# A change to a kernel

A Trainium2 kernel in raw Bass. Each change is traced through the code before it is run; then its result is given, and at the end why.

## The inputs

From the reference program:

~~~python
kernel_name = 'mk_adj_preln_d2_adj_r2_103d2d'
_drawn_inputs = setup_inputs
def setup_inputs(seed: int=0):
    np.random.seed(seed)
    _w = jnp.asarray
    def _rec_inputs():
        import jax
        import jax.numpy as jnp
        _gk = jax.random.key(seed)
        x = -0.000929 + 1 * jax.random.normal(jax.random.fold_in(_gk, 1), (4096, 128), jnp.float32)
        _w = (1.0 + jnp.arange(4096, dtype=jnp.float32)) ** (-0.5)
        _w = _w / _w.mean()
        _pij = jnp.clip(0.000976562 * _w[:, None] * _w[None, :], 0.0, 1.0)
        _a = jax.random.uniform(jax.random.fold_in(_gk, 2), (4096, 4096)) < _pij
        _a = jnp.logical_or(_a, jnp.eye(4096, dtype=bool))
        _af = _a.astype(jnp.float32)
        adj = _af
        return (x, adj)
    x, adj = _rec_inputs()
    def _L0_gnn_setup():
        import jax, jax.numpy as jnp
        import numpy as np
        N = 4096
        D = 128
        EDGE_P = 0.005
        key = jax.random.key(seed)
        kx, ka, kb = jax.random.split(key, 3)
        x = jax.random.normal(kx, (N, D), dtype=jnp.float32)
        adj = (jax.random.uniform(ka, (N, N)) < EDGE_P).astype(jnp.float32)
        adj = jnp.maximum(adj, jnp.eye(N, dtype=jnp.float32))
        beta = jax.random.uniform(kb, (1,), dtype=jnp.float32)
        return {'x': x, 'adj': adj, 'beta': beta}
    _L0_gnn_all = _L0_gnn_setup()
    _L0_gnn_in = {k: v for k, v in _L0_gnn_all.items() if k in ('beta',)}
    del _L0_gnn_all
    def _L1_gnn_setup():
        import jax, jax.numpy as jnp
        import numpy as np
        key = jax.random.key(seed)
        k1, k2, k3, k4 = jax.random.split(key, 4)
        n, in_dim, out_dim = (8192, 128, 128)
        h = jax.random.normal(k1, (n, in_dim), dtype=jnp.float32)
        adj = jax.random.uniform(k2, (n, n), dtype=jnp.float32)
        W_self = jax.random.normal(k3, (in_dim, out_dim), dtype=jnp.float32) * (1.0 / np.sqrt(in_dim))
        W_neigh = jax.random.normal(k4, (in_dim, out_dim), dtype=jnp.float32) * (1.0 / np.sqrt(in_dim))
        return {'h': h, 'adj': adj, 'W_self': W_self, 'W_neigh': W_neigh}
    _L1_gnn_all = _L1_gnn_setup()
    _L1_gnn_in = {k: v for k, v in _L1_gnn_all.items() if k in ('W_self', 'W_neigh')}
    del _L1_gnn_all
    return {'x': x, 'adj': adj, 'L0_gnn_beta': _L0_gnn_in['beta'], 'L1_gnn_W_self': _L1_gnn_in['W_self'], 'L1_gnn_W_neigh': _L1_gnn_in['W_neigh']}
def setup_inputs(seed=0):
    import zlib
    import numpy as np
    out = dict(_drawn_inputs(seed))
    spreads = {}
    factors = {}
    for name, (base, spread) in spreads.items():
        noise = np.random.default_rng([zlib.crc32(name.encode()), seed]).standard_normal(out[name].shape)
        drawn = base * np.exp(spread * noise) if base else spread * noise
        out[name] = jnp.asarray(drawn.astype(out[name].dtype))
    for name, factor in factors.items():
        out[name] = (out[name] * factor).astype(out[name].dtype)
    return out
~~~

## The kernel

This version passes the check below. Parts that the changes do not touch are left out, as marked.

~~~python
import concourse.bass as bass
from concourse import mybir
from contextlib import ExitStack
def gnn_program(nc, x_in, adj_in, beta_in, w_self_in, w_neigh_in, out):
    fp32, fp16, bf16, fp8 = mybir.dt.float32, mybir.dt.float16, mybir.dt.bfloat16, mybir.dt.float8e4
    u8 = mybir.dt.uint8
    ALU, ACT = mybir.AluOpType, mybir.ActivationFunctionType
    N, D = x_in.shape
    P = 128
    T = N // P
    ROWS = 512
    TPS = ROWS // P
    NS = N // ROWS
    PAIRS = T // 2
    PIECES = PAIRS // 2
    PW = 4 * P
    UNROLL = 4
    WS = 1024.0
    HS = 256.0
    CREDIT_ADJ = 3
    E_BITS = 14
    LN2 = 0.6931471805599453
    MASK = 2.0 ** 30
    EPS = 1e-5
    FP8_ONE, FP8_MINUS_ONE = 0x38, 0xB8
    TW = 2 * D + 1
    XP = 4
    TX = T // XP
# ... lines 29 to 32 left out
    with ctx:
        def sb(name, shape, dt):
            return ctx.enter_context(nc.sbuf_tensor(name, shape, dt))
        def sem(name):
            return ctx.enter_context(nc.semaphore(name))
# ... lines 38 to 50 left out
        ps = ctx.enter_context(nc.psum_tensor("ps", [P, 8, 512], fp32))
# ... lines 52 to 54 left out
        def early(count, dt):
            size = count * (2 if dt == fp16 else 4)
            ap = adj_t[:, room[0]:room[0] + size].bitcast(dt)
            room[0] += size
            return ap
# ... lines 60 to 72 left out
        def late(count, dt):
            size = count * (2 if dt == fp16 else 4) // 4
            ap = stage[:, room2[0]:room2[0] + size]
            room2[0] += size
            return ap if dt == fp32 else ap.bitcast(dt)
        w_in = late(2 * D, fp32)
        w_hi, w_lo = late(2 * D, fp16), late(2 * D, fp16)
# ... lines 80 to 94 left out
        rden = small[:, 20:24]
        stats2 = small[:, 24:30]
        mv2 = small[:, 30:32]
        mean2 = scales2[:, 0:T]
        var2 = scales2[:, T:2 * T]
        def agg_bank(g):
            return 4 * ((g + 1) % 2)
        def post_bank(g):
            return agg_bank(g) if g < NS - 1 else agg_bank(g + 1)
        def transpose_bank(g):
            return 4 + g if g < 4 else g - 4
        def tab(t, lo=0, hi=TW):
            return table[:, t * TW + lo:t * TW + hi]
        tab_v = table[:, :].rearrange("p (t w) -> p t w", w=TW)
        acc_v = acc_sb[:, :].rearrange("p (t w) -> p t w", w=TW)
        s_x = [sem(f"x_loaded{i}") for i in range(XP)]
        s_beta = sem("beta_loaded")
        s_w = sem("weights_loaded")
        s_stage = [sem(f"stage_loaded{i}") for i in range(2)]
# ... lines 114 to 130 left out
        s_ulo = sem("unit_lo_ready")
        s_hh = sem("table_high_by_gpsimd")
        s_hh_act = sem("table_high_by_scalar")
        s_tab = sem("table_ready")
        s_adjm1 = sem("adjm1_ready")
# ... lines 136 to 144 left out
        s_den = sem("denominator_step")
        s_rows = sem("rows_step")
        s_pool_waited = sem("pool_waited")
        s_dve_waited = sem("dve_waited")
# ... lines 149 to 154 left out
        s_ident2 = sem("ident2_ready")
        s_agg = sem("agg_ready")
        s_aggden = sem("agg_step")
        s_neigh = sem("neigh_ready")
        s_wsplit = sem("weights_split")
        s_post_t = sem("post_transposed")
        s_post_c = sem("post_copied")
        s_post_m = sem("post_multiplied")
        s_res = sem("result_ready")
        RS = 8
        CREDIT = 2
        ONE = 1
        block = ctx.enter_context(nc.Block())
        @block.sync
        def _(sp):
            sp.dma_start(beta, beta_in.partition_broadcast(P)).then_inc(s_beta, 16)
            for i in range(XP):
                sp.dma_start(x_sb[:, i * TX * D:(i + 1) * TX * D].rearrange("p (t d) -> p t d", d=D),
                             x_v[:, TX * i:TX * (i + 1), :]).then_inc(s_x[i], 16)
            with sp.Fori(0, NS) as s:
                with sp.Fori(0, PIECES // 2) as q:
                    for i in range(2):
                        sp.wait_ge(s_adjm1, s * PAIRS + q * 4 + (2 * i - 4 + 2 + CREDIT_ADJ))
                        sp.dma_start(stage[:, i * TPS * PW:(i + 1) * TPS * PW].rearrange("p (t c) -> p t c", c=PW),
                                     adj_v[:, bass.ds(s * TPS, TPS), bass.ds(q * 2 * PW + i * PW, PW)]
                                     ).then_inc(s_stage[i], 16)
            sp.wait_ge(s_adjm1, NS * PAIRS + CREDIT_ADJ)
            sp.dma_start(w_in[:, 0:D], w_neigh_in).then_inc(s_w, 16)
            sp.dma_start(w_in[:, D:2 * D], w_self_in).then_inc(s_w, 16)
            for g in range(NS - 1):
                sp.wait_ge(s_res, g + 1)
                sp.dma_start(out_v[:, g * TPS:(g + 1) * TPS, :],
                             x_sb[:, g * ROWS:(g + 1) * ROWS].rearrange("p (t d) -> p t d", d=D)).then_inc(s_out, 16)
            for a, b in ((T - TPS, T - 1), (T - 1, T)):
                sp.wait_ge(s_res, NS - 1 + b - (T - TPS))
                sp.dma_start(out_v[:, a:b, :], x_sb[:, a * D:b * D].rearrange("p (t d) -> p t d", d=D)).then_inc(s_out, 16)
            sp.wait_ge(s_out, 16 * (NS + 1))
        @block.gpsimd
        def _(pool):
            pool.memset(c_scale, HS).then_inc(s_first, 1)
            pool.memset(c_minus, -1.0).then_inc(s_first, 1)
            pool.memset(neg_half, -0.5).then_inc(s_first, 1)
            pool.memset(ident, 0.0).then_inc(s_ident, 1)
            pool.memset(ones_w, 1.0).then_inc(s_first, 1)
            pool.memset(tab_v[:, :, 2 * D:TW], 1.0).then_inc(s_first, 1)
            pool.wait_ge(s_ident, 1)
            pool.affine_select(out=ident, in_=ident, compare_op=ALU.not_equal, fill=1.0, base=0,
                               pattern=[[-1, P]], channel_multiplier=1).then_inc(s_ident, 1)
            pool.wait_ge(s_first, 3)
            hv = h_f.rearrange("p (t d) -> p t d", d=D)
            def high_parts(g):
                pool.wait_ge(s_h, (g + 1) * TPS)
                pool.tensor_copy(tab_v[:, g * TPS:(g + 1) * TPS, D:2 * D], hv[:, g * TPS:(g + 1) * TPS, :]).then_inc(s_hh, 1)
            def low_parts(g):
                a, b = g * TPS, (g + 1) * TPS
                if g < 2:
                    pool.wait_ge(s_hh, g + 1)
                else:
                    pool.wait_ge(s_hh_act, g - 1)
                pool.tensor_tensor(tab_v[:, a:b, 0:D], hv[:, a:b, :], tab_v[:, a:b, D:2 * D], ALU.subtract
                                   ).then_inc(s_tab, 1)
            def inverse_std(i):
                part = slice(i * TX, (i + 1) * TX)
                pool.wait_ge(s_var, i + 1)
                pool.tensor_tensor(rstd[:, part], var_e[:, part], neg_half, ALU.pow).then_inc(s_rstd, 1)
            def inverse_norm(i):
                part = slice(i * TX, (i + 1) * TX)
                pool.wait_ge(s_norm2, i + 1)
                pool.tensor_tensor(rnorm[:, part], norm2_g[:, part], neg_half, ALU.pow).then_inc(s_rnorm, 1)
# ... lines 224 to 230 left out
            for t in range(TPS):
                pool.tensor_scalar(u_f[:, t * D:(t + 1) * D], h_f[:, t * D:(t + 1) * D], rnorm[:, t:t + 1], HS,
                                   ALU.mult, ALU.mult).then_inc(s_unit_p, 1)
            for i in range(2, XP):
                inverse_norm(i)
            def convert(u):
                slot, half = u // 2, u % 2
                src = stage[:, slot * TPS * PW:(slot + 1) * TPS * PW].rearrange("p (t c) -> p t c", c=PW)
                dst = adjm1b[:, half * TPS * 2 * P:(half + 1) * TPS * 2 * P].rearrange("p (t c) -> p t c", c=2 * P)
                pool.tensor_scalar(dst, src[:, :, half * 2 * P:(half + 1) * 2 * P], -FP8_MINUS_ONE, FP8_MINUS_ONE,
                                   ALU.mult, ALU.add).then_inc(s_adjm1, 1)
            def scales_of_x2(s):
                var, mean = var2[:, s * TPS:(s + 1) * TPS], mean2[:, s * TPS:(s + 1) * TPS]
                at = s * 3
                pool.wait_ge(s_var2, (s + 1) * TPS)
                pool.tensor_tensor(var, var, neg_half[:, 0:TPS], ALU.pow).then_inc(s_pool2, 1)
                pool.wait_ge(s_pool2, at + 1)
                pool.tensor_tensor(var, var, c_scale, ALU.mult).then_inc(s_pool2, 1)
                pool.wait_ge(s_pool2, at + 2)
                pool.tensor_tensor(mean, mean, var, ALU.mult).then_inc(s_pool2, 1)
                pool.wait_ge(s_pool2, at + 3)
                pool.tensor_tensor(mean, mean, c_minus, ALU.mult).then_inc(s_rs2, 1)
            for n in range(PAIRS):
                if n % 2 == 0:
                    pool.wait_ge(s_stage[n // 2 % 2], (n // UNROLL + 1) * 16)
                if n >= 2:
                    pool.wait_ge(s_scores, n - 1 + CREDIT)
                convert(n % UNROLL)
                if n == 1:
                    high_parts(0)
                    low_parts(0)
                    high_parts(1)
                    low_parts(1)
                elif n % 2 == 0 and 4 <= n + 2 < PAIRS:
                    low_parts(n // 2 + 1)
            for s in range(1, NS):
                with pool.Fori(0, PAIRS // UNROLL) as k:
                    for u in range(UNROLL):
                        if u % 2 == 0:
                            pool.wait_ge(s_stage[u // 2], (k + (s * (PIECES // 2) + 1)) * 16)
                        pool.wait_ge(s_scores, k * UNROLL + (s * PAIRS + u - 1 + CREDIT))
                        pool.sem_inc(s_pool_waited, 1)
                        convert(u)
                if s >= 2:
# ... lines 275 to 283 left out
        def _(act):
            act.preload_act_table(ACT.Exp)
            def unit_high(g):
                act.wait_ge(s_tp, g + 1)
                act.activation(unit_t[:, g * ROWS:(g + 1) * ROWS], ps[:, transpose_bank(g), :], ACT.Copy
                               ).then_inc(s_uhi, 1)
            for i in range(XP):
                act.wait_ge(s_scales, i + 1)
                for t in range(i * TX, (i + 1) * TX):
                    act.activation(h_f[:, t * D:(t + 1) * D], x_sb[:, t * D:(t + 1) * D], ACT.Relu,
                                   bias=bias_h[:, t:t + 1], scale=scale_h[:, t:t + 1]).then_inc(s_h, 1)
            act.wait_ge(s_rnorm_s, 1)
            act.wait_ge(s_h, T)
            for t in range(TPS, 2 * TPS):
                act.activation(u_f[:, t * D:(t + 1) * D], h_f[:, t * D:(t + 1) * D], ACT.Copy,
                               scale=rnorm_s[:, t:t + 1]).then_inc(s_unit_a, 1)
            hv = h_f.rearrange("p (t d) -> p t d", d=D)
            def table_high(g):
                act.activation(tab_v[:, g * TPS:(g + 1) * TPS, D:2 * D], hv[:, g * TPS:(g + 1) * TPS, :], ACT.Copy
                               ).then_inc(s_hh_act, 1)
            for g in range(0, NS, 2):
                unit_high(g)
                unit_high(g + 1)
                if g + 2 < NS:
                    table_high(g + 2)
                    table_high(g + 3)
            def evacuate(s):
                act.wait_ge(s_pvlo, s * PAIRS + CREDIT)
                act.wait_ge(s_rows, s * (TPS * RS) + ONE)
                act.activation(acc_v[:, 2:TPS, :], ps[:, 2:TPS, 0:TW], ACT.Copy).then_inc(s_evac_a, 1)
            def exps(s, k, evacuated):
                for u in range(UNROLL):
                    n = s * PAIRS + k * UNROLL + u
                    bank = 4 + 2 * (u % 2)
                    hi = e_hi[:, (u % 2) * 2 * ROWS:(u % 2 + 1) * 2 * ROWS]
                    sc = ps[:, bank:bank + 2, :].rearrange("p a b -> p (a b)")
                    if u == 1 and evacuated:
                        evacuate(s)
                    act.wait_ge(s_scores, n + 1 + CREDIT)
                    act.wait_ge(s_pvhi, n - 1 + CREDIT)
                    act.wait_ge(s_adjt, n - 1 + CREDIT)
                    act.activation(hi, sc, ACT.Exp, bias=exp_bias, scale=exp_scale).then_inc(s_ehi, 1)
                    act.activation(sc, sc, ACT.Exp, bias=exp_bias, scale=exp_scale).then_inc(s_exp, 1)
            with act.Fori(0, PAIRS // UNROLL) as k:
                exps(0, k, False)
            with act.Fori(1, NS) as s:
                exps(s, 0, True)
                with act.Fori(1, PAIRS // UNROLL) as k:
                    exps(s, k, False)
            for t in range(T):
                if t == TPS:
                    evacuate(NS)
                if t % TPS == 0:
                    act.wait_ge(s_rs2, t // TPS + 1)
                act.activation(h2_f[:, t * D:(t + 1) * D], x_sb[:, t * D:(t + 1) * D], ACT.Relu,
                               bias=mean2[:, t:t + 1], scale=var2[:, t:t + 1]).then_inc(s_h2, 1)
            for g in range(NS):
                b0 = post_bank(g)
                if g >= 1:
                    act.wait_ge(s_post_m, g)
                for i in range(2 if g < NS - 1 else 1):
                    act.wait_ge(s_post_t, 2 * g + i + 1)
                    act.activation(parts_t[:, i * 2 * ROWS:(i + 1) * 2 * ROWS], ps[:, b0 + i, :].bitcast(fp16), ACT.Copy
                                   ).then_inc(s_post_c, 1)
            for t in range(TPS):
                own = slice(t * P, (t + 1) * P)
                act.wait_ge(s_post_t, 2 * NS + t)
                act.activation(parts_t[:, 2 * ROWS:4 * ROWS].rearrange("p (a c) -> p a c", a=2)[:, :, own],
                               ps[:, post_bank(NS - 1) + 1, :].bitcast(fp16).rearrange("p (a c) -> p a c", a=2)[:, :, own],
                               ACT.Copy).then_inc(s_post_c, 1)
        @block.vector
        def _(dve):
            steps = [0]
            def then(ins):
                steps[0] += 1
                ins.then_inc(s_step, 1)
                dve.wait_ge(s_step, steps[0])
            mv_v = mv.rearrange("p (t c) -> p t c", c=2)
            def variances(i):
                dve.wait_ge(s_x[i], 16)
                for t in range(i * TX, (i + 1) * TX):
                    last = dve.bn_stats(stats[:, t * 6:(t + 1) * 6], x_sb[:, t * D:(t + 1) * D])
                then(last)
                for t in range(i * TX, (i + 1) * TX):
                    last = dve.bn_aggr(mv[:, t * 2:(t + 1) * 2], stats[:, t * 6:(t + 1) * 6])
                then(last)
                dve.tensor_scalar(var_e[:, i * TX:(i + 1) * TX], mv_v[:, i * TX:(i + 1) * TX, 1], EPS, None,
                                  ALU.add).then_inc(s_var, 1)
            def scales(i):
                part = slice(i * TX, (i + 1) * TX)
                dve.wait_ge(s_rstd, i + 1)
                then(dve.tensor_scalar(scale_h[:, part], rstd[:, part], HS, None, ALU.mult))
                dve.scalar_tensor_tensor(bias_h[:, part], mv_v[:, part, 0], -1.0, scale_h[:, part],
                                         ALU.mult, ALU.mult).then_inc(s_scales, 1)
            def norms(i):
                part = slice(i * TX, (i + 1) * TX)
                for t in range(i * TX, (i + 1) * TX):
                    dve.wait_ge(s_h, t + 1)
                    last = dve.tensor_tensor_reduce(
                        out=u_f[:, t * D:(t + 1) * D], in0=h_f[:, t * D:(t + 1) * D], in1=h_f[:, t * D:(t + 1) * D],
                        scale=1.0, scalar=0.0, op0=ALU.mult, op1=ALU.add, accum_out=norm2[:, t:t + 1])
                then(last)
                dve.tensor_scalar(norm2_g[:, part], norm2[:, part], 1e-20, None, ALU.max).then_inc(s_norm2, 1)
            def units(i):
                dve.wait_ge(s_rnorm, i + 1)
                for t in range(i * TX, (i + 1) * TX):
                    dve.tensor_scalar(u_f[:, t * D:(t + 1) * D], h_f[:, t * D:(t + 1) * D], rnorm[:, t:t + 1], HS,
                                      ALU.mult, ALU.mult).then_inc(s_unit, 1)
            def unit_low(g):
                dve.wait_ge(s_uhi, g + 1)
                dve.tensor_tensor(unit_t[:, N + g * ROWS:N + (g + 1) * ROWS], ps[:, transpose_bank(g), :],
                                  unit_t[:, g * ROWS:(g + 1) * ROWS], ALU.subtract).then_inc(s_ulo, 1)
# ... lines 396 to 411 left out
            dve.wait_ge(s_ident, 2)
            dve.tensor_scalar(mask_id[:, :], ident, b_inv, MASK * HS * HS, ALU.mult, ALU.mult).then_inc(s_maskid, 1)
            variances(0)
            variances(1)
# ... lines 416 to 423 left out
            dve.wait_ge(s_rnorm, 1)
            dve.tensor_scalar(rnorm_s, rnorm[:, 0:TX], HS, None, ALU.mult).then_inc(s_rnorm_s, 1)
            norms(2)
            units(1)
# ... lines 428 to 436 left out
            def finish_rows(step, done, x_row, acc, at, mean_dst, var_dst):
                def after(i):
                    dve.wait_ge(s_rows, at + i + ONE)
                ne, den, r = no_edge[:, 0:1], den_s[:, 0:1], rden[:, 0:1]
                if step == 0:
                    dve.wait_ge(s_evac_v, done + ONE)
                    dve.wait_ge(s_evac_a, done + ONE)
                    dve.tensor_scalar(ne, acc(2 * D, 1), 0.0, None, ALU.is_equal).then_inc(s_rows, 1)
                    after(1)
                    dve.scalar_tensor_tensor(den, acc(2 * D, 1), HS, ne, ALU.mult, ALU.add).then_inc(s_rows, 1)
                    after(2)
                    dve.reciprocal(r, den).then_inc(s_rows, 1)
                if step == 1:
                    after(3)
                    dve.scalar_tensor_tensor(x_row, acc(0, D), r, x_row, ALU.mult, ALU.add).then_inc(s_rows, 1)
                if step == 2:
                    after(4)
                    dve.scalar_tensor_tensor(x_row, acc(D, D), r, x_row, ALU.mult, ALU.add).then_inc(s_rows, 1)
                    after(5)
                    dve.scalar_tensor_tensor(x_row, mean_h[:, :], ne, x_row, ALU.mult, ALU.add).then_inc(s_rows, 1)
                if step == 3:
                    after(6)
                    dve.sem_inc(s_dve_waited, 1)
                    dve.bn_stats(stats2, x_row).then_inc(s_rows, 1)
                    after(7)
                    dve.sem_inc(s_dve_waited, 1)
                    dve.bn_aggr(mv2, stats2).then_inc(s_rows, 1)
                    after(8)
                    dve.tensor_copy(mean_dst, mv2[:, 0:1])
                    dve.tensor_scalar(var_dst, mv2[:, 1:2], EPS, None, ALU.add).then_inc(s_var2, 1)
            def transposed_edges(at, slot, pairs_before):
                dve.wait_ge(s_ehi, pairs_before + 1)
                dve.tensor_scalar(adj_tb[:, at], e_hi[:, slot * 2 * ROWS:(slot + 1) * 2 * ROWS], 0.0, FP8_ONE,
                                  ALU.is_gt, ALU.mult).then_inc(s_adjt, 1)
            h2_v = h2_f.rearrange("p (t d) -> p t d", d=D)
            def second_table(g):
                a, b = g * TPS, (g + 1) * TPS
                dve.wait_ge(s_h2, (g + 1) * TPS)
                dve.tensor_copy(tab_v[:, a:b, D:2 * D], h2_v[:, a:b, :]).then_inc(s_hh2, 1)
                dve.wait_ge(s_hh2, g + 1)
                dve.tensor_tensor(tab_v[:, a:b, 0:D], h2_v[:, a:b, :], tab_v[:, a:b, D:2 * D], ALU.subtract
                                  ).then_inc(s_tab2, 1)
# ... lines 479 to 498 left out
            def evacuate(s):
                dve.wait_ge(s_pvlo, s * PAIRS + (PAIRS + CREDIT))
                dve.tensor_copy(acc_v[:, 0:2, :], ps[:, 0:2, 0:TW]).then_inc(s_evac_v, 1)
            transposed_edges(slice(0, 2 * ROWS), 0, 0)
            with dve.Fori(0, PAIRS // UNROLL) as k:
# ... lines 504 to 514 left out
            last_rows = [x_sb[:, (T - TPS + t) * D:(T - TPS + t + 1) * D] for t in range(TPS)]
            dve.wait_ge(s_evac_v, NS + ONE)
            dve.wait_ge(s_evac_a, NS + ONE)
            then(dve.tensor_scalar(no_edge, acc_v[:, :, 2 * D], 0.0, None, ALU.is_equal))
            then(dve.scalar_tensor_tensor(den_s, acc_v[:, :, 2 * D], HS, no_edge, ALU.mult, ALU.add))
            then(dve.reciprocal(rden, den_s))
            second_table(1)
            for t in range(TPS):
                last = dve.scalar_tensor_tensor(last_rows[t], acc_v[:, t, 0:D], rden[:, t:t + 1], last_rows[t],
                                                ALU.mult, ALU.add)
            then(last)
            second_table(2)
            for t in range(TPS):
                last = dve.scalar_tensor_tensor(last_rows[t], acc_v[:, t, D:2 * D], rden[:, t:t + 1], last_rows[t],
                                                ALU.mult, ALU.add)
            then(last)
            second_table(3)
            for t in range(TPS):
                last = dve.scalar_tensor_tensor(last_rows[t], mean_h[:, :], no_edge[:, t:t + 1], last_rows[t],
                                                ALU.mult, ALU.add)
            then(last)
            last_st = acc_sb[:, 0:TPS * 6]
# ... lines 537 to 543 left out
            then(dve.tensor_copy(mean2[:, T - TPS:T], last_mv[:, :, 0]))
            dve.tensor_scalar(var2[:, T - TPS:T], last_mv[:, :, 1], EPS, None, ALU.add).then_inc(s_var2, TPS)
            for g in range(4, NS - 1):
                second_table(g)
            dve.wait_ge(s_w, 32)
            then(dve.tensor_scalar(w_hi, w_in, WS, None, ALU.mult))
            dve.scalar_tensor_tensor(w_lo, w_in, WS, w_hi, ALU.mult, ALU.subtract).then_inc(s_wsplit, 1)
            second_table(NS - 1)
            xg = x_sb[:, :].rearrange("p (g r) -> p g r", r=ROWS)
            for g in range(NS - 1):
                b0 = agg_bank(g)
                dve.wait_ge(s_agg, g + 1)
                then(dve.tensor_scalar(den_s, ps[:, b0:b0 + 4, 2 * D], 1.0, None, ALU.max))
                then(dve.reciprocal(rden, den_s))
                for t in range(TPS):
                    last = dve.tensor_scalar(neigh[:, t * D:(t + 1) * D], ps[:, b0 + t, 0:D], rden[:, t:t + 1], None,
                                             ALU.mult)
                then(last)
                for t in range(TPS):
                    last = dve.scalar_tensor_tensor(neigh[:, t * D:(t + 1) * D], ps[:, b0 + t, D:2 * D],
                                                    rden[:, t:t + 1], neigh[:, t * D:(t + 1) * D], ALU.mult, ALU.add)
                then(last)
                then(dve.tensor_copy(neigh_p[:, 0:ROWS], neigh))
                dve.tensor_tensor(neigh_p[:, ROWS:2 * ROWS], neigh, neigh_p[:, 0:ROWS], ALU.subtract
                                  ).then_inc(s_neigh, 1)
                dve.wait_ge(s_post_m, g + 1)
                dve.scalar_tensor_tensor(xg[:, g, :], ps[:, post_bank(g) + 2, :], 1.0 / (HS * WS), xg[:, g, :],
                                         ALU.mult, ALU.add).then_inc(s_res, 1)
            g = NS - 1
            for t in range(TPS):
                own, low = slice(t * D, (t + 1) * D), slice(ROWS + t * D, ROWS + (t + 1) * D)
                bank = agg_bank(g) + t
                dve.wait_ge(s_agg, g + t + 1)
                then(dve.tensor_scalar(den_s[:, t:t + 1], ps[:, bank, 2 * D:TW], 1.0, None, ALU.max))
                then(dve.reciprocal(rden[:, t:t + 1], den_s[:, t:t + 1]))
                then(dve.tensor_scalar(neigh[:, own], ps[:, bank, 0:D], rden[:, t:t + 1], None, ALU.mult))
                then(dve.scalar_tensor_tensor(neigh[:, own], ps[:, bank, D:2 * D], rden[:, t:t + 1], neigh[:, own],
                                              ALU.mult, ALU.add))
                then(dve.tensor_copy(neigh_p[:, own], neigh[:, own]))
                dve.tensor_tensor(neigh_p[:, low], neigh[:, own], neigh_p[:, own], ALU.subtract).then_inc(s_neigh, 1)
                dve.wait_ge(s_post_m, g + t + 1)
                dve.scalar_tensor_tensor(xg[:, g, own], ps[:, post_bank(g) + 2, own], 1.0 / (HS * WS), xg[:, g, own],
                                         ALU.mult, ALU.add).then_inc(s_res, 1)
        @block.tensor
        def _(pe):
            pe.wait_ge(s_ident, 2)
            def unit_transpose(g):
                if g == 0:
                    pe.wait_ge(s_unit_p, TPS)
                elif g == 1:
                    pe.wait_ge(s_unit_a, TPS)
                else:
                    pe.wait_ge(s_unit, (g - 1) * TPS)
                for t in range(TPS):
                    at = (g * TPS + t) * D
                    last = pe.transpose(ps[:, transpose_bank(g), t * P:(t + 1) * P], u_f[:, at:at + D], ident)
                last.then_inc(s_tp, 1)
            def scores(s, pair, par, n):
                pe.wait_ge(s_elo, n - 1 + CREDIT)
                pe.wait_ge(s_adjm1, n + 1 + CREDIT_ADJ)
                for c in range(2):
                    dst = ps[:, 4 + 2 * par + c, :]
                    ch = pair * (2 * P) + c * P
                    hi_j, lo_j = unit_t[:, bass.ds(ch, P)], unit_t[:, bass.ds(N + ch, P)]
# ... lines 608 to 616 left out
            def attend(part, pair, par, n, start=False, end=False):
                high = part is e_hi
                lo = 0 if high else D
                if high:
                    pe.wait_ge(s_ehi, n + 1)
                else:
                    pe.wait_ge(s_elo, n + 1 + CREDIT)
                for c in range(2):
                    mov = table[:, bass.ds((pair * 2 + c) * TW + lo, TW - lo)]
                    for t in range(TPS):
                        at = par * 2 * ROWS + c * ROWS + t * P
                        last = pe.matmul(ps[:, t, lo:TW], part[:, at:at + P], mov,
                                         start=start and c == 0, stop=end and c == 1)
                last.then_inc(s_pvhi if high else s_pvlo, 1)
            EARLY = NS - 2
            for g in range(EARLY):
# ... lines 633 to 640 left out
            with pe.Fori(0, NS) as s:
                def body(k, first, end):
                    for u in range(UNROLL):
# ... lines 644 to 648 left out
                        else:
                            with pe.If(s < NS - 1):
                                scores(nc.s_assert_within(s + 1, 1, NS - 1, skip_runtime_bounds_check_because=
                                    "the branch is not taken in the last supertile"), 0, 0, n + 1)
                        if first and u == 0:
                            pe.wait_ge(s_ulo, NS)
                            pe.wait_ge(s_evac_v, s + ONE)
                            pe.wait_ge(s_evac_a, s + ONE)
                        if u % 2 == 0:
                            pe.wait_ge(s_tab, k * 2 + (u // 2 + 1))
                        attend(e_hi, k * UNROLL + u, u % 2, n, start=first and u == 0)
                        if not (first and u == 0):
                            attend(e_lo, k * UNROLL + (u - 1), (u - 1) % 2, n - 1)
                    if end:
                        with pe.If(s < 1):
                            for t in range(T):
                                for lo in (0, D):
                                    pe.matmul(ps[:, 0, 3 * D:4 * D], ones_w[:, :], tab(t, lo, lo + D),
                                                     start=False, stop=False, skip_group_check=True)
                        attend(e_lo, PAIRS - 1, (PAIRS - 1) % 2, n, end=True)
# ... lines 669 to 671 left out
                body(PAIRS // UNROLL - 1, False, True)
            def transpose_parts(g, which, tiles):
                dst = ps[:, post_bank(g) + which, :].bitcast(fp16)
                for part in range(2):
                    for t in tiles:
                        if which == 1:
                            src = neigh_p[:, part * ROWS + t * D:part * ROWS + (t + 1) * D]
                        else:
                            src = tab(g * TPS + t, D - part * D, 2 * D - part * D)
                        at = part * ROWS + t * P
                        last = pe.transpose(dst[:, at:at + P], src, ident2)
                last.then_inc(s_post_t, 1)
            def multiply_parts(g, which, tiles):
                w = slice(D - which * D, 2 * D - which * D)
                for t in tiles:
                    at = which * 2 * ROWS + t * P
                    high, low = parts_t[:, at:at + P], parts_t[:, at + ROWS:at + ROWS + P]
                    for i, (a, b) in enumerate(((low, w_hi), (high, w_lo), (high, w_hi))):
                        last = pe.matmul(ps[:, post_bank(g) + 2, t * P:(t + 1) * P], a, b[:, w],
                                         start=(which == 0 and t == 0 and i == 0), stop=(which == 1 and i == 2),
                                         skip_group_check=True)
                if which == 1:
                    last.then_inc(s_post_m, 1)
            ALL = range(TPS)
            pe.wait_ge(s_adjt, NS * PAIRS + CREDIT)
            def aggregate(g, t, b):
                at = (g * T + b) * ROWS + t * P
                return pe.matmul(ps[:, agg_bank(g) + t, 0:TW], adj_t[:, at:at + P], tab(b), start=(b == 0),
                                 stop=(b == T - 1))
            for g in range(NS - 1):
                if g == 1:
                    pe.wait_ge(s_evac_v, NS + ONE)
                    pe.wait_ge(s_evac_a, NS + ONE)
                if g >= 2:
                    pe.wait_ge(s_res, g - 1)
                for b in range(T):
                    if g == 0 and b % TPS == 0:
                        pe.wait_ge(s_tab2, b // TPS + 1)
                    for t in ALL:
                        last = aggregate(g, t, b)
                    if g >= 1 and b == T // 4:
                        if g == 1:
                            pe.wait_ge(s_ident2, 2)
                            pe.wait_ge(s_wsplit, 1)
                        pe.wait_ge(s_neigh, g)
                        transpose_parts(g - 1, 0, ALL)
                        transpose_parts(g - 1, 1, ALL)
                    if g >= 1 and b == T // 2:
                        pe.wait_ge(s_post_c, 2 * g)
                        multiply_parts(g - 1, 0, ALL)
                        multiply_parts(g - 1, 1, ALL)
                last.then_inc(s_agg, 1)
            g = NS - 1
            pe.wait_ge(s_res, g - 1)
            for t in ALL:
                for b in range(T):
                    last = aggregate(g, t, b)
                    if t == 0 and b == T * 3 // 4:
                        pe.wait_ge(s_neigh, g)
                        transpose_parts(g - 1, 0, ALL)
                        transpose_parts(g - 1, 1, ALL)
                    if t == 1 and b == T // 4:
                        pe.wait_ge(s_post_c, 2 * g)
                        multiply_parts(g - 1, 0, ALL)
                        multiply_parts(g - 1, 1, ALL)
                    if t == 1 and b == T - 1:
                        pe.wait_ge(s_res, g)
                        transpose_parts(g, 0, ALL)
                    if t == 2 and b == T // 2:
                        pe.wait_ge(s_neigh, g + 1)
                        transpose_parts(g, 1, [0])
                        pe.wait_ge(s_post_c, 2 * g + 1)
                        multiply_parts(g, 0, ALL)
                    if t == 2 and b == T - 1:
                        pe.wait_ge(s_post_c, 2 * g + 2)
                        multiply_parts(g, 1, [0])
                    if t == 3 and b == T // 4:
                        pe.wait_ge(s_neigh, g + 2)
                        transpose_parts(g, 1, [1])
                    if t == 3 and b == T // 2:
                        pe.wait_ge(s_post_c, 2 * g + 3)
                        multiply_parts(g, 1, [1])
                        pe.wait_ge(s_neigh, g + 3)
                        transpose_parts(g, 1, [2])
                    if t == 3 and b == T * 3 // 4:
                        pe.wait_ge(s_post_c, 2 * g + 4)
                        multiply_parts(g, 1, [2])
                last.then_inc(s_agg, 1)
            pe.wait_ge(s_neigh, g + 4)
            transpose_parts(g, 1, [3])
            pe.wait_ge(s_post_c, 2 * g + 5)
            multiply_parts(g, 1, [3])
_INS = ["x", "adj", "L0_gnn_beta", "L1_gnn_W_self", "L1_gnn_W_neigh"]
def kernel(**inputs):
    import numpy as _np
    import concourse.bacc as _bacc
    from concourse import mybir as _mybir
    from concourse.bass_utils import run_bass_kernel_spmd as _run
    nc = _bacc.Bacc("TRN2", target_bir_lowering=False, num_devices=1)
    arrays, args = {}, []
    for name in _INS:
        a = _np.ascontiguousarray(inputs[name])
        arrays[f"in_{name}_dram"] = a
        args.append(nc.dram_tensor(f"in_{name}_dram", a.shape, _mybir.dt.from_np(a.dtype), kind="ExternalInput").ap())
    shape = inputs["x"].shape
    args.append(nc.dram_tensor("out_0_dram", shape, _mybir.dt.float32, kind="ExternalOutput").ap())
    gnn_program(nc, *args)
    r = _run(nc, [arrays], core_ids=[0])
    return r.results[0]["out_0_dram"]
~~~

## The check

Each version is built for the chip and then run in the instruction-level simulator with its race detector on. The run must end, and the outputs must be finite and agree with the reference within bounds. A version can fail by a data race, a semaphore race, a deadlock, NaN or inf, wrong values, a read of memory that it has not written, or a refusal by the build. The simulator fills memory that was never written with NaN and refuses most reads of bytes that still belong to an earlier tile.

## Change 1, to the kernel above

~~~diff
--- before.py
+++ after.py
@@ -161,6 +161,7 @@
         s_post_c = sem("post_copied")
         s_post_m = sem("post_multiplied")
         s_res = sem("result_ready")
+        HIGH_BY_ACT = (2, 3)
         RS = 8
         CREDIT = 2
         ONE = 1
@@ -186,7 +187,7 @@
                 sp.dma_start(out_v[:, g * TPS:(g + 1) * TPS, :],
                              x_sb[:, g * ROWS:(g + 1) * ROWS].rearrange("p (t d) -> p t d", d=D)).then_inc(s_out, 16)
             for a, b in ((T - TPS, T - 1), (T - 1, T)):
-                sp.wait_ge(s_res, NS - 1 + b - (T - TPS))
+                sp.wait_ge(s_res, NS + 1 + b - (T - 1))
                 sp.dma_start(out_v[:, a:b, :], x_sb[:, a * D:b * D].rearrange("p (t d) -> p t d", d=D)).then_inc(s_out, 16)
             sp.wait_ge(s_out, 16 * (NS + 1))
         @block.gpsimd
@@ -207,10 +208,10 @@
                 pool.tensor_copy(tab_v[:, g * TPS:(g + 1) * TPS, D:2 * D], hv[:, g * TPS:(g + 1) * TPS, :]).then_inc(s_hh, 1)
             def low_parts(g):
                 a, b = g * TPS, (g + 1) * TPS
-                if g < 2:
-                    pool.wait_ge(s_hh, g + 1)
+                if g in HIGH_BY_ACT:
+                    pool.wait_ge(s_hh_act, g - 1)
                 else:
-                    pool.wait_ge(s_hh_act, g - 1)
+                    pool.wait_ge(s_hh, g + 1 if g < 2 else g - 1)
                 pool.tensor_tensor(tab_v[:, a:b, 0:D], hv[:, a:b, :], tab_v[:, a:b, D:2 * D], ALU.subtract
                                    ).then_inc(s_tab, 1)
             def inverse_std(i):
@@ -262,7 +263,10 @@
                     high_parts(1)
                     low_parts(1)
                 elif n % 2 == 0 and 4 <= n + 2 < PAIRS:
-                    low_parts(n // 2 + 1)
+                    g = n // 2 + 1
+                    if g not in HIGH_BY_ACT:
+                        high_parts(g)
+                    low_parts(g)
             for s in range(1, NS):
                 with pool.Fori(0, PAIRS // UNROLL) as k:
                     for u in range(UNROLL):
@@ -304,12 +308,12 @@
             for g in range(0, NS, 2):
                 unit_high(g)
                 unit_high(g + 1)
-                if g + 2 < NS:
-                    table_high(g + 2)
-                    table_high(g + 3)
+                if g == 0:
+                    for tg in HIGH_BY_ACT:
+                        table_high(tg)
             def evacuate(s):
                 act.wait_ge(s_pvlo, s * PAIRS + CREDIT)
-                act.wait_ge(s_rows, s * (TPS * RS) + ONE)
+                act.wait_ge(s_rows, s * (TPS * RS) + (ONE - 2))
                 act.activation(acc_v[:, 2:TPS, :], ps[:, 2:TPS, 0:TW], ACT.Copy).then_inc(s_evac_a, 1)
             def exps(s, k, evacuated):
                 for u in range(UNROLL):
@@ -345,9 +349,8 @@
                     act.wait_ge(s_post_t, 2 * g + i + 1)
                     act.activation(parts_t[:, i * 2 * ROWS:(i + 1) * 2 * ROWS], ps[:, b0 + i, :].bitcast(fp16), ACT.Copy
                                    ).then_inc(s_post_c, 1)
-            for t in range(TPS):
-                own = slice(t * P, (t + 1) * P)
-                act.wait_ge(s_post_t, 2 * NS + t)
+            for i, own in enumerate((slice(0, 2 * P), slice(2 * P, 3 * P), slice(3 * P, 4 * P))):
+                act.wait_ge(s_post_t, 2 * NS + i)
                 act.activation(parts_t[:, 2 * ROWS:4 * ROWS].rearrange("p (a c) -> p a c", a=2)[:, :, own],
                                ps[:, post_bank(NS - 1) + 1, :].bitcast(fp16).rearrange("p (a c) -> p a c", a=2)[:, :, own],
                                ACT.Copy).then_inc(s_post_c, 1)
@@ -550,6 +553,10 @@
             dve.scalar_tensor_tensor(w_lo, w_in, WS, w_hi, ALU.mult, ALU.subtract).then_inc(s_wsplit, 1)
             second_table(NS - 1)
             xg = x_sb[:, :].rearrange("p (g r) -> p g r", r=ROWS)
+            def result(g, cols, products):
+                dve.wait_ge(s_post_m, products)
+                dve.scalar_tensor_tensor(xg[:, g, cols], ps[:, post_bank(g) + 2, cols], 1.0 / (HS * WS), xg[:, g, cols],
+                                         ALU.mult, ALU.add).then_inc(s_res, 1)
             for g in range(NS - 1):
                 b0 = agg_bank(g)
                 dve.wait_ge(s_agg, g + 1)
@@ -566,9 +573,8 @@
                 then(dve.tensor_copy(neigh_p[:, 0:ROWS], neigh))
                 dve.tensor_tensor(neigh_p[:, ROWS:2 * ROWS], neigh, neigh_p[:, 0:ROWS], ALU.subtract
                                   ).then_inc(s_neigh, 1)
-                dve.wait_ge(s_post_m, g + 1)
-                dve.scalar_tensor_tensor(xg[:, g, :], ps[:, post_bank(g) + 2, :], 1.0 / (HS * WS), xg[:, g, :],
-                                         ALU.mult, ALU.add).then_inc(s_res, 1)
+                if g < NS - 2:
+                    result(g, slice(0, ROWS), g + 1)
             g = NS - 1
             for t in range(TPS):
                 own, low = slice(t * D, (t + 1) * D), slice(ROWS + t * D, ROWS + (t + 1) * D)
@@ -579,11 +585,16 @@
                 then(dve.tensor_scalar(neigh[:, own], ps[:, bank, 0:D], rden[:, t:t + 1], None, ALU.mult))
                 then(dve.scalar_tensor_tensor(neigh[:, own], ps[:, bank, D:2 * D], rden[:, t:t + 1], neigh[:, own],
                                               ALU.mult, ALU.add))
+                if t == 0:
+                    dve.wait_ge(s_post_t, 2 * g)
                 then(dve.tensor_copy(neigh_p[:, own], neigh[:, own]))
                 dve.tensor_tensor(neigh_p[:, low], neigh[:, own], neigh_p[:, own], ALU.subtract).then_inc(s_neigh, 1)
-                dve.wait_ge(s_post_m, g + t + 1)
-                dve.scalar_tensor_tensor(xg[:, g, own], ps[:, post_bank(g) + 2, own], 1.0 / (HS * WS), xg[:, g, own],
-                                         ALU.mult, ALU.add).then_inc(s_res, 1)
+                if t == 1:
+                    result(g - 1, slice(0, ROWS), g)
+                if t == 2:
+                    result(g, slice(0, 2 * D), g + 1)
+            result(g, slice(2 * D, 3 * D), g + 2)
+            result(g, slice(3 * D, 4 * D), g + 3)
         @block.tensor
         def _(pe):
             pe.wait_ge(s_ident, 2)
@@ -726,40 +737,35 @@
             for t in ALL:
                 for b in range(T):
                     last = aggregate(g, t, b)
-                    if t == 0 and b == T * 3 // 4:
+                    if t == 1 and b == T // 4:
                         pe.wait_ge(s_neigh, g)
                         transpose_parts(g - 1, 0, ALL)
                         transpose_parts(g - 1, 1, ALL)
-                    if t == 1 and b == T // 4:
+                    if t == 2 and b == T // 8:
                         pe.wait_ge(s_post_c, 2 * g)
                         multiply_parts(g - 1, 0, ALL)
                         multiply_parts(g - 1, 1, ALL)
-                    if t == 1 and b == T - 1:
+                        transpose_parts(g, 0, ALL)
+                    if t == 2 and b == T * 3 // 4:
+                        pe.wait_ge(s_neigh, g + 2)
+                        transpose_parts(g, 1, [0, 1])
+                    if t == 2 and b == T - 1:
                         pe.wait_ge(s_res, g)
-                        transpose_parts(g, 0, ALL)
-                    if t == 2 and b == T // 2:
-                        pe.wait_ge(s_neigh, g + 1)
-                        transpose_parts(g, 1, [0])
                         pe.wait_ge(s_post_c, 2 * g + 1)
                         multiply_parts(g, 0, ALL)
-                    if t == 2 and b == T - 1:
+                    if t == 3 and b == T // 4:
                         pe.wait_ge(s_post_c, 2 * g + 2)
-                        multiply_parts(g, 1, [0])
-                    if t == 3 and b == T // 4:
-                        pe.wait_ge(s_neigh, g + 2)
-                        transpose_parts(g, 1, [1])
-                    if t == 3 and b == T // 2:
-                        pe.wait_ge(s_post_c, 2 * g + 3)
-                        multiply_parts(g, 1, [1])
+                        multiply_parts(g, 1, [0, 1])
+                    if t == 3 and b == T * 5 // 8:
                         pe.wait_ge(s_neigh, g + 3)
                         transpose_parts(g, 1, [2])
-                    if t == 3 and b == T * 3 // 4:
-                        pe.wait_ge(s_post_c, 2 * g + 4)
+                    if t == 3 and b == T - 2:
+                        pe.wait_ge(s_post_c, 2 * g + 3)
                         multiply_parts(g, 1, [2])
                 last.then_inc(s_agg, 1)
             pe.wait_ge(s_neigh, g + 4)
             transpose_parts(g, 1, [3])
-            pe.wait_ge(s_post_c, 2 * g + 5)
+            pe.wait_ge(s_post_c, 2 * g + 4)
             multiply_parts(g, 1, [3])
 _INS = ["x", "adj", "L0_gnn_beta", "L1_gnn_W_self", "L1_gnn_W_neigh"]
 def kernel(**inputs):
~~~

### Trace

Constants: N=4096, T=32, TPS=4, NS=8, PAIRS=16, RS=8, CREDIT=2, ONE=1; last group g=7.

1. Hunks.
- H1: new `HIGH_BY_ACT = (2, 3)`.
- H2: SP waits on `s_res` for the last two output DMAs.
- H3: `low_parts` waits on `s_hh_act` or `s_hh`.
- H4: Pool runs `high_parts(g)` for g=4..7 (`tab_v`, `h_f`, `s_h`, `s_hh`).
- H5: ACT `table_high` only for 2, 3.
- H6: ACT `evacuate` waits for `s_rows` two lower (`acc_v[:, 2:4]`, banks 2, 3).
- H7: ACT tail copies become three (`parts_t`, bank 5, `s_post_t`, `s_post_c`).
- H8: DVE `result()`; result 6 deferred; new `s_post_t` wait; tail results merged (bank 6, `s_res`, `neigh_p`).
- H9: PE last-group schedule (banks 0-6).

2. H3-H5. Pool calls at n=2,4,...,12 give g=2..7. `s_hh` reaches 1, 2 for g=0, 1, then 3..6 for g=4..7; `low_parts` waits g-1 = 3..6. These match. `s_hh_act` reaches 1, 2; the waits for g=2, 3 are 1, 2. `high_parts` waits `s_h >= (g+1)*4`, so `h_f` is written. Operands are SBUF only, legal for GpSimd. PE reads the table after `s_tab`, whose order is unchanged. Closed.

3. H6. `s_rows` gets 8 increments per row tile; the seventh is `bn_stats`, the eighth `bn_aggr`. The last reader of `acc` is the fifth (`acc(D, D)`). The new wait is 32s-1, two below the old 32s+1, so the sixth of the last tile has completed. `after(5)` puts the sixth behind the fifth. The offset at which `finish_rows` is driven lies in left-out lines (479-514); by the printed RS arithmetic the `acc` reads precede the overwrite.

4. H2. The new waits are 8+1+31-31 = 9 and 8+1+32-31 = 10. DVE increments `s_res` six times (g=0..5), then result(6)=7, result(7, 0:256)=8, (256:384)=9, (384:512)=10. Tiles 28-30 need 9 and tile 31 needs 10, which is what SP waits for.

5. Banks. agg_bank(7) = 4*(8%2) = 0, banks 0-3. agg_bank(6) = 4, banks 4-7. post_bank(6) = 4, post_bank(7) = agg_bank(8) = 4. So for both 6 and 7 the transposes go to banks 4 and 5 and the products to bank 6.

6. Counts. `s_post_t`: 12 after groups 0-5, 13 and 14 for group 6, 15 for (7,0), 16 for [0,1], 17 for [2], 18 for [3]. ACT waits 13, 14, then 15 (after `s_post_m >= 7`), then 16, 17, 18. `s_post_c` follows the same numbering, and PE waits 14, 15, 16, 17, 18. `s_post_m`: 7 for group 6, 8, 9, 10 in the tail; DVE waits g=7, g+1=8, 9, 10. All are reachable values.

7. Deadlock? DVE t=0 waits `s_agg >= 8` (end of PE t=0), then `s_post_t >= 14`. PE gives 14 at t=1, b=8 and needs `s_neigh >= 7`, which DVE gave in group 6 with no result wait behind it. DVE t=1 needs `s_agg >= 9`, gives `s_neigh` 9, then waits `s_post_m >= 7`. PE gives 7 at t=2, b=4, needing only `s_post_c >= 14`. PE b=24 needs `s_neigh >= 9` and b=31 needs `s_res >= 7`; both arrive. DVE t=2 needs `s_agg >= 10`, gives `s_neigh` 10, then waits `s_post_m >= 8`, given at t=3, b=8. PE b=20 needs `s_neigh >= 10`, b=30 gives `s_post_m` 9, then `s_agg` 11 and `s_neigh` 11 follow. No cycle appears.

8. `neigh_p`. DVE t=0 overwrites columns read by `transpose_parts(6, 1, ALL)`; `dve.wait_ge(s_post_t, 2 * g)` = 14 orders it. In the tail each tile has its own columns, and the transposes wait `s_neigh` 9, 10, 11. The DVE reads of banks 4-7 for group 6 precede `s_neigh` 7, which gates the transposes into 4 and 5.

9. Banks 4 and 5. `transpose_parts(7,0)` overwrites bank 4 after `s_post_c >= 14`, so copy 13 is done. Bank 5 [0,1] follows the same wait. Transpose [2] at t=3, b=20 follows `s_post_c >= 16`, and transpose [3] follows `>= 17` at b=30. No PE write meets an ACT read of these banks.

10. `parts_t`. Copy 15 overwrites the low half after `s_post_m >= 7`. Copy 16 follows it on ACT. Copies 17 and 18 write the columns of tiles 2 and 3, last read by multiply(6,1), which is covered by `s_post_m` 7. These hold.

11. Bank 6, group 6 to 7. `multiply_parts(7,0,ALL)` starts with start=True after `s_res >= 7`, so result(6) has read the bank. The bits are cleared once, the four tiles overwrite, and the which=1 matmuls accumulate.

12. Bank 6 inside group 7. Is each DVE read of the bank kept apart from PE writes to its other columns? The Trainium skill, "PSUM — Partial Sum Buffer", states that two engines on one bank and quadrant collide even at disjoint columns.
- Old code: multiply [1] followed `s_post_c` 17, from transpose [1], from `s_neigh` 9. DVE issued that increment after the result of tile 0 on its in-order queue. Multiply [2] followed `s_neigh` 10 (after result 1), and multiply [3] followed `s_neigh` 11 (after result 2). Every write to bank 6 stood behind the previous read.
- New code: DVE order is `s_neigh` 10, result(7, 0:256) after `s_post_m >= 8`, tile 3 work, `s_neigh` 11, result(256:384), result(384:512).
- `multiply_parts(g, 1, [2])` at b=30 writes bank 6 columns 256:384 after `s_post_c >= 17`. That chain is copy 17, transpose [2], `s_neigh` 10. `s_neigh` 10 precedes result(7, 0:256). The last `s_res` wait on PE is 7, and this read gives 8. Nothing orders the read against this write.
- `multiply_parts(g, 1, [3])` writes columns 384:512 after `s_post_c >= 18`, from transpose [3], from `s_neigh` 11. result(256:384) is issued after `s_neigh` 11 and waits only `s_post_m >= 9`. PE does not wait `s_res >= 9`. This is a second unordered pair on bank 6, all 128 partitions.
The bytes are disjoint, but the bank is shared with no semaphore between the engines.

13. Weighing. Counts, SP waits, table split and the deadlock chain close. The relaxed `s_rows` wait closes on the printed arithmetic, with its driver unseen. The missing order in step 12 exists on every schedule, although actual overlap in time is only possible: by timing the DVE read probably finishes before the matmul. A detector that compares bytes alone would let it through, but the old code ordered exactly these pairs. The first to be met is result(7, 0:256) against multiply [2]. The forecast is a PSUM bank conflict on bank 6.

Verdict before the run: it fails with a data race (chance of passing: 36 in 100).

### Result

The version failed with a data race.

~~~text
PsumBankConflict: PSUM bank conflict (core 0): PE WRITE(ps) and the earlier DVE READ(ps) both use PSUM bank 6, partitions 0-31, and nothing orders them: the earlier instruction is DVE instruction #884 and engine PE is only synchronized with DVE instructions through #883.
Prior Instruction I-1708 : DVE TensorScalarPtr wait:S[post_multiplied]>=8 out=[dt.float32@x_sb_set+3584:[[4096, 128], [1, 256]]] in=[dt.float32@ps_set+3072:[[4096, 128], [1, 256]], 0.000003814697265625, dt.float32@x_sb_set+3584:[[4096, 128], [1, 256]]] op0=AluOpType.mult reverse0=False op1=AluOpType.add reverse1=False apply_transpose=False is_tensor_scalar_addr=False is_scalar_tensor_tensor=True is_tensor_tensor_scan=False negate_second_output=False  update:S[result_ready]++1
Current Instruction I-3984 :  PE Matmult wait:S[post_copied]>=17 out=[dt.float32@ps_set+3328:[[4096, 128], [1, 128]]] in=[dt.float16@stage_set+512:[[8192, 128], [1, 128]], dt.float16@stage_set+4992:[[8192, 128], [1, 128]]] start_tensor_calc=False stop_tensor_calc=False tile_size=(128, 128) tile_position=(0, 0) 
~~~

## Trying a fix

Step 12 found this. The PE product that waits for post_copied 17 writes bank 6 columns 256:384. DVE #884 reads columns 0:256 and gives `s_res` 8, while PE is ordered only through #883. The last product needs `s_res` 9 likewise.

~~~diff
--- before.py
+++ after.py
@@ -761,4 +761,5 @@
                         transpose_parts(g, 1, [2])
                     if t == 3 and b == T - 2:
+                        pe.wait_ge(s_res, g + 1)
                         pe.wait_ge(s_post_c, 2 * g + 3)
                         multiply_parts(g, 1, [2])
@@ -766,4 +767,5 @@
             pe.wait_ge(s_neigh, g + 4)
             transpose_parts(g, 1, [3])
+            pe.wait_ge(s_res, g + 2)
             pe.wait_ge(s_post_c, 2 * g + 4)
             multiply_parts(g, 1, [3])
~~~

The waits for 8 and 9 put each bank 6 read before the next product. The 8 needs `s_post_m` 8, given at t=3, b=8, before the wait at b=30. The 9 needs `s_post_m` 9 from b=30 and `s_agg` 11, both issued earlier on PE, so no cycle forms. Banks 4 and 5 are already ordered by `s_post_c`. The remaining risk is the lowered `s_rows` wait, whose driver is in left-out lines, and any fault that the first one hid. Chance of passing: 89 in 100.

The patched version passed the check.

The run confirms that the patched version meets the check; it was not run on a chip. The two waits cure the fault and keep change 1. They give up the overlap of each read with the next product in bank 6. No run tested the wait for 9 alone. Another place to mend is DVE: each of the two results could stand before the `s_neigh` increment, 10 or 11, that it now follows.

## Why change 1 failed

The rule that decides the case is given by the message and by the Trainium skill, "PSUM — Partial Sum Buffer": two engines on one bank and quadrant need an order even at disjoint columns. Before the change, each tile's `s_neigh` increment followed the previous tile's result on DVE, which ordered these pairs.

A chip is exposed too: if the accesses overlap, that page reports `PSUM_COLLISION` and mostly wrong read data. Whether they overlap in time was not run.

The trace in hindsight. Step 12 decided it, and step 13 ranked the reported pair first. Step 3 rested on left-out lines, the driver of `finish_rows`; the patched version keeps `(ONE - 2)` and passes, so the simulator accepts that wait. The doubt in step 13 about a detector that compares bytes alone is settled: it compares bank and quadrant. The second pair of step 12 was not reported, since the run stopped first; the patched version orders it with its wait for `s_res` 9.

To carry over. When a change moves or merges DVE reads of a PSUM bank that PE is still filling tile by tile, trace each later matmul's wait chain back to the exact DVE increment and check that it is the read's own or one on a later DVE compute instruction or drain. The same holds for any two engines that touch one bank and quadrant, even at disjoint columns.
